# A change to a kernel

A Trainium2 kernel in raw Bass. Each change is traced through the code before it is run; then its result is given, and at the end why.

## The inputs

From the reference program:

~~~python
kernel_name = 'mk_lm_tower_d1_tok_ids1024_r4_e821d6'
~~~

The reference program's inputs, by name, type and shape:

~~~text
x: int32 [8, 512]
L0_tok_codebook: float32 [2048, 256]
L0_tok_W1: float32 [256, 1024]
L0_tok_b1: float32 [1024]
L0_tok_W2: float32 [1024, 256]
L0_tok_b2: float32 [256]
L0_attn_Wq: float32 [128, 1024]
L0_attn_Wk: float32 [128, 256]
L0_attn_Wv: float32 [128, 256]
L0_attn_Wo: float32 [1024, 256]
L0_attn_q_phase_angle: float32 [16]
L0_attn_alibi_log_slopes: float32 [16]
L0_ffn_U1: float32 [256, 64]
L0_ffn_V1: float32 [64, 1024]
L0_ffn_b1: float32 [1024]
L0_ffn_U2: float32 [1024, 64]
L0_ffn_V2: float32 [64, 256]
L0_ffn_b2: float32 [256]
~~~

## The kernel

This version passes the check below. Parts that the changes do not touch are left out, as marked.

~~~python
import concourse.bass as bass
from concourse import mybir
from contextlib import ExitStack
F32 = mybir.dt.float32
F32R = mybir.dt.float32r
I32 = mybir.dt.int32
U32 = mybir.dt.uint32
ALU = mybir.AluOpType
ACT = mybir.ActivationFunctionType
P = 128
ROWS, DIM, HID = 2048, 256, 1024
B, T = 8, 512
NT = T // P
HEADS, D, KVH = 16, 64, 4
REP = HEADS // KVH
PAIRS = HEADS // 2
RANK, FF = 64, 1024
KD = DIM // P
KH = HID // P
KF = FF // P
EPS = 1e-5
TRI = T * (NT + 1) // 2
ROW = DIM + P + KVH * D
MASKED = 1e30
LEAST_SLOPE = 1e-10
Q_AT = {3: 0, 0: 512, 2: 640, 1: 1024}
K_AT = {0: 0, 1: 512, 3: 896, 2: 1024}
Q_ORDER = (3, 2, 0, 1)
UNITS = ((3,), (2, 0), (1,))
UNIT_AT = {3: 0, 2: 0, 0: 384, 1: 0}
UNIT_OF = {3: 0, 2: 1, 0: 1, 1: 2}
UNIT_DONE = (1, 3, 4)
def lm_tower(nc, x, codebook, W1, b1, W2, b2, Wq, Wk, Wv, Wo, angle, log_slope, U1, V1, c1, U2, V2, c2, out):
    table = nc.dram_tensor("token_table", (ROWS, ROW), F32, kind="Internal").ap()
    early_rows = nc.dram_tensor("early_rows", (ROWS, DIM + P), F32, kind="Internal").ap()
    early_values = nc.dram_tensor("early_values", (ROWS, KVH * D), F32, kind="Internal").ap()
    with ExitStack() as ctx:
        def sem(name):
            return ctx.enter_context(nc.semaphore(name))
        def sb(name, shape, dt=F32):
            return ctx.enter_context(nc.sbuf_tensor(name, shape, dt))
        ident = sb("ident", [P, P])
        causal = sb("causal", [P, TRI])
        slope = sb("slope", [P, HEADS])
# ... lines 45 to 59 left out
        scratch = sb("scratch", [P, T])
        tokens = [scratch[:, t * P:(t + 1) * P] for t in range(NT)]
        vals = xn
        ps = ctx.enter_context(nc.psum_tensor("ps", [P, 8 * 512], F32))
        def bank(n):
            return ps[:, n * 512:(n + 1) * 512]
        with ExitStack() as part:
# ... lines 67 to 69 left out
def token_table(nc, part, env):
    g = env
    bank, ident, causal, slope = g["bank"], g["ident"], g["causal"], g["slope"]
    def sem(name):
        return part.enter_context(nc.semaphore(name))
    def sb(name, shape, dt=F32):
        return part.enter_context(nc.sbuf_tensor(name, shape, dt))
    CH = 512
    NC = ROWS // CH
    STEPS = NC * KH
    BEHIND, HID_RING = 2, 4
    w1_f, w2_f = sb("w1_f", [P, KD, HID]), sb("w2_f", [P, KH, DIM])
    w1_hi, w1_lo = sb("w1_hi", [P, KD, HID], F32R), sb("w1_lo", [P, KD, HID], F32R)
# ... lines 83 to 87 left out
    ang, turns_i, turns = sb("ang", [P, HEADS]), sb("turns_i", [P, HEADS], I32), sb("turns", [P, HEADS])
    sin_t, half, cos_t, inv = sb("sin_t", [P, HEADS]), sb("half", [P, HEADS]), sb("cos_t", [P, HEADS]), sb("inv", [P, HEADS])
    ls = sb("ls", [P, HEADS])
# ... lines 91 to 95 left out
    made = sb("made", [P, NT, DIM + P])
    row_stats, row_mv = sb("row_stats", [P, NT, 6]), sb("row_mv", [P, NT, 2])
    var, guess, tmp, power = (sb("row_var", [P, NT]), sb("row_guess", [P, NT]), sb("row_tmp", [P, NT]),
                              sb("row_power", [P, NT]))
    tok_hi, tok_lo, wv_hi, wv_lo, tokens, vals = (g["tok_hi"], g["tok_lo"], g["wv_hi"], g["wv_lo"], g["tokens"],
                                                  g["vals"])
    w1_in, w2_in = [sem(f"w1_in{k}") for k in range(KD)], [sem(f"w2_in{k}") for k in range(4)]
    rows_in, b_in = [sem(f"rows_in{n}") for n in range(2)], sem("b_in")
    ang_in, wq_in, rest_in, idx_in, early_in = sem("ang_in"), sem("wq_in"), sem("rest_in"), sem("idx_in"), sem("early_in")
    w1_high, w1_low, w2_high, w2_low, wv_low = (sem("w1_high"), sem("w1_low"), sem("w2_high"), sem("w2_low"),
                                                sem("wv_low"))
    ident_done, pool_step, v_step, trig_in, trig_out = (sem("ident_done"), sem("pool_step"), sem("v_step"),
                                                        sem("trig_in"), sem("trig_out"))
# ... lines 109 to 112 left out
    row_half, row_kept = sem("row_half"), sem("row_kept")
# ... lines 114 to 117 left out
    def hid_bank(n):
        return bank(n % 2)
    def ct_bank(k):
        return bank(2 + k)
    def row_bank(t):
        return bank(4 + t)[:, 0:DIM]
    def twice(t, n):
        return t.rearrange("p (n d) -> p n d", n=n).unsqueeze(2).broadcast_to([P, n, 2, D])
    flat = lambda t: t[:, :, :].rearrange("p a b -> p (a b)")
    halves = {6: (wv_hi, wv_lo, wv_f[:, :]),
              7: (g["wk_hi"][:, :, :, :], g["wk_lo"][:, :, :, :], twice(wk_f[:, :], KVH)),
              8: (g["u1_hi"][:, :, :, :], g["u1_lo"][:, :, :, :], twice(flat(u1_f), KD)),
              9: (g["v1_hi"][:, :], g["v1_lo"][:, :], v1_f[:, :]),
              10: (g["v2_hi"][:, :], g["v2_lo"][:, :], v2_f[:, :]),
              11: (g["wo_hi"][:, 0:4, :], g["wo_lo"][:, 0:4, :], wo_f[:, 0:4, :]),
              12: (g["wo_hi"][:, 4:8, :], g["wo_lo"][:, 4:8, :], wo_f[:, 4:8, :])}
    TURN_AT, VALUES_AT = 5, 7
    with nc.Block() as block:
        @block.sync
        def _(sp):
            def load_rows(i):
                if i >= 2:
                    sp.wait_ge(ct_full, KD * (i - 1))
                sp.dma_start(rows[:, i % 2, :, :], g["codebook"][i * CH:(i + 1) * CH, :].rearrange("(t p) n -> p t n", p=P))\
                    .then_inc(rows_in[i % 2], 16)
            load_rows(0)
            for k in range(KD):
                sp.dma_start(w1_f[:, k, :], g["W1"][k * P:(k + 1) * P, :]).then_inc(w1_in[k], 16)
                if k == 0:
                    sp.dma_start(b1_col[:, :], g["b1"].rearrange("(k p) -> p k", p=P), allow_slow_non_contiguous=True)\
                        .then_inc(b_in, 16)
            for k in range(4):
                sp.dma_start(w2_f[:, 2 * k:2 * k + 2, :], g["W2"][2 * k * P:(2 * k + 2) * P, :]
                             .rearrange("(k p) n -> p k n", p=P)).then_inc(w2_in[k], 16)
            sp.dma_start(b2_row[:, :], g["b2"].partition_broadcast(P)).then_inc(b_in, 16)
            for i in range(1, NC):
                load_rows(i)
            for i in range(NC):
                of_chunk = lambda t: t[i * CH:(i + 1) * CH, :].rearrange("(t p) n -> p t n", p=P)
                sp.wait_ge(pos_normed, i + 1)
                sp.dma_start(of_chunk(g["early_rows"]), made[:, :, :]).then_inc(early_in, 16)
                sp.dma_start(of_chunk(g["table"])[:, :, 0:DIM + P], made[:, :, :]).then_inc(g["left_in"], 16)
                if i < NC - 1:
                    sp.wait_ge(v_kept, 2 * i + 2)
                    sp.dma_start(of_chunk(g["early_values"]), vals[:, :, :]).then_inc(g["values_in"], 16)
                    sp.dma_start(of_chunk(g["table"])[:, :, DIM + P:ROW], vals[:, :, :]).then_inc(g["right_in"], 16)
            sp.wait_ge(idx_in, 16)
            sp.wait_ge(early_in, 16 * NC)
        @block.gpsimd
        def _(pool):
            steps = [0]
            def step(ins):
                steps[0] += 1
                ins.then_inc(pool_step, 1)
                pool.wait_ge(pool_step, steps[0])
            step(pool.memset(ident[:, :], 0.0))
            pool.affine_select(out=ident[:, :], in_=ident[:, :], compare_op=ALU.not_equal, fill=1.0, base=0,
                               pattern=[[-1, P]], channel_multiplier=1).then_inc(ident_done, 1)
            pool.dma_start(ang[:, :], g["angle"].partition_broadcast(P)).then_inc(ang_in, 16)
            pool.dma_start(ls[:, :], g["log_slope"].partition_broadcast(P)).then_inc(ang_in, 16)
            step(pool.iota(key_i, pattern=[[1, T]], base=0, channel_multiplier=0))
            for q in range(NT):
                n = P * (q + 1)
                step(pool.tensor_copy(causal[:, Q_AT[q]:Q_AT[q] + n], key_i[:, 0:n]))
                step(pool.affine_select(out=causal[:, Q_AT[q]:Q_AT[q] + n], in_=causal[:, Q_AT[q]:Q_AT[q] + n],
                                        compare_op=ALU.is_ge, fill=MASKED, base=P * q, pattern=[[-1, n]],
                                        channel_multiplier=1))
            pool.memset(power[:, :], -0.5).then_inc(half_set, 1)
            pool.wait_ge(w1_in[KD - 1], 16)
            pool.dma_start(wq_f[:, :], g["Wq"]).then_inc(wq_in, 16)
            pool.dma_start(wk_f[:, :], g["Wk"]).then_inc(rest_in, 16)
            pool.dma_start(wv_f[:, :], g["Wv"]).then_inc(rest_in, 16)
            pool.dma_start(u1_f[:, :, :], g["U1"].rearrange("(k p) n -> p k n", p=P)).then_inc(rest_in, 16)
            pool.dma_start(v1_f[0:RANK, :], g["V1"]).then_inc(rest_in, 16)
            pool.dma_start(v1_f[RANK:P, :], g["V1"]).then_inc(rest_in, 16)
            pool.dma_start(g["u2"][:, :, :], g["U2"].rearrange("(k p) n -> p k n", p=P)).then_inc(rest_in, 16)
            pool.dma_start(v2_f[0:RANK, :], g["V2"]).then_inc(rest_in, 16)
            pool.dma_start(v2_f[RANK:P, :], g["V2"]).then_inc(rest_in, 16)
            pool.dma_start(wo_f[:, :, :], g["Wo"].rearrange("(k p) n -> p k n", p=P)).then_inc(rest_in, 16)
            pool.dma_start(g["c1_col"][:, :], g["c1"].rearrange("(k p) -> p k", p=P), allow_slow_non_contiguous=True).then_inc(rest_in, 16)
            pool.dma_start(g["c2_row"][:, :], g["c2"].partition_broadcast(P)).then_inc(rest_in, 16)
            pool.dma_start(g["idx"][:, :, :], g["x"].rearrange("b (t p) -> p b t", p=P),
                           allow_slow_non_contiguous=True).then_inc(idx_in, 16)
            pool.wait_ge(half_set, 1)
            for i in range(NC):
                pool.wait_ge(var_done, i + 1)
                pool.tensor_tensor(guess[:, :], var[:, :], power[:, :], ALU.pow).then_inc(guess_done, 1)
        @block.scalar
        def _(act):
            def ct_highs(i):
                for k in range(KD):
                    act.wait_ge(ct_full, KD * i + k + 1)
                    if i >= 2:
                        act.wait_ge(hid_full, KH * (i - 1))
                    act.activation(ct_hi[:, i % 2, k, :], ct_bank(k), ACT.Copy).then_inc(ct_high, 1)
            def tok_highs(i):
                act.wait_ge(tok_full, i + 1)
                if i >= 1:
                    act.wait_ge(v_full, 2 * i)
                act.activation(tok_hi, ct_bank(0), ACT.Copy).then_inc(tok_high, 1)
            def keep_values(i):
                if i >= 1:
                    act.wait_ge(g["values_in"], 16 * i)
                    act.wait_ge(g["right_in"], 16 * i)
                for n in range(2):
                    act.wait_ge(v_full, 2 * i + n + 1)
                    act.activation(vals[:, 2 * n:2 * n + 2, :], ct_bank(1 - n).rearrange("p (t c) -> p t c", t=2),
                                   ACT.Copy).then_inc(v_kept, 1)
            ct_highs(0)
            for k in range(KD):
                act.wait_ge(w1_in[k], 16)
                act.activation(w1_hi[:, k, :], w1_f[:, k, :], ACT.Copy).then_inc(w1_high, 1)
            act.wait_ge(trig_in, 1)
            act.activation(sin_t[:, :], ang[:, :], ACT.Sin).then_inc(trig_out, 1)
            act.activation(half[:, :], ang[:, :], ACT.Sin, scale=0.5).then_inc(trig_out, 1)
            act.activation(slope[:, :], ls[:, :], ACT.Exp).then_inc(trig_out, 1)
            for n in range(STEPS):
                i, m = divmod(n, KH)
                if n < 4:
                    act.wait_ge(w2_in[n], 16)
                    act.activation(w2_hi[:, 2 * n:2 * n + 2, :], w2_f[:, 2 * n:2 * n + 2, :], ACT.Copy).then_inc(w2_high, 1)
                if n == 0:
                    act.wait_ge(b_in, 32)
                act.wait_ge(hid_full, n + 1)
                if n >= 2:
                    act.wait_ge(hid_low, n - 1)
                act.activation(hid[:, n % 2, :], hid_bank(n), ACT.Gelu_apprx_tanh, bias=b1_col[:, m:m + 1])\
                    .then_inc(hid_made, 1)
                if n >= HID_RING:
                    act.wait_ge(hid_used, n - HID_RING + 1)
                act.wait_ge(hid_made, n + 1)
                act.activation(hid_hi[:, n % HID_RING, :], hid[:, n % 2, :], ACT.Copy).then_inc(hid_high, 1)
                if m == 3 and i + 1 < NC:
                    ct_highs(i + 1)
                if i >= 1 and m == TURN_AT:
                    tok_highs(i - 1)
                if i >= 1 and m == VALUES_AT:
                    keep_values(i - 1)
                if n in halves:
                    hi, _, full = halves[n]
                    act.wait_ge(rest_in, 16 * 11)
                    act.activation(hi, full, ACT.Copy).then_inc(rest_high, 1)
        @block.vector
        def _(dve):
            steps = [0]
            def step(ins):
                steps[0] += 1
                ins.then_inc(v_step, 1)
                dve.wait_ge(v_step, steps[0])
            def ct_lows(i):
                for k in range(KD):
                    dve.wait_ge(ct_high, KD * i + k + 1)
                    dve.tensor_tensor(ct_lo[:, i % 2, k, :], ct_bank(k), ct_hi[:, i % 2, k, :].bitcast(F32), ALU.subtract)\
                        .then_inc(ct_low, 1)
            def keep_rows(i):
                for n in range(2):
                    if i >= 1:
                        dve.wait_ge(early_in, 16 * i)
                        dve.wait_ge(g["left_in"], 16 * i)
                    if n == 0:
                        dve.wait_ge(row_half, i + 1)
                    else:
                        dve.wait_ge(hid_used, KH * (i + 1))
                    both = g["ps"][:, (4 + 2 * n) * 512:(6 + 2 * n) * 512].rearrange("p (t c) -> p t c", t=2)[:, :, 0:DIM]
                    dve.tensor_tensor(made[:, 2 * n:2 * n + 2, 0:DIM], both,
                                      b2_row[:, :].unsqueeze(1).broadcast_to([P, 2, DIM]), ALU.add).then_inc(row_kept, 1)
            def norm_front(i):
                dve.wait_ge(row_kept, 2 * i + 2)
                if i >= 1:
                    dve.wait_ge(guess_done, i)
                for t in range(NT):
                    ins = dve.bn_stats(row_stats[:, t, :], made[:, t, 0:DIM])
                step(ins)
                for t in range(NT):
                    ins = dve.bn_aggr(row_mv[:, t, :], row_stats[:, t, :])
                step(ins)
                dve.tensor_scalar(var[:, :], row_mv[:, :, 1], EPS, None, ALU.add).then_inc(var_done, 1)
# ... lines 295 to 310 left out
            def tok_lows(i):
                dve.wait_ge(tok_high, i + 1)
                dve.tensor_tensor(tok_lo, ct_bank(0), tok_hi.bitcast(F32), ALU.subtract).then_inc(tok_low, 1)
            pairs = lambda t, e: t[:, :].rearrange("p (h d e) -> p h d e", h=HEADS, e=2)[:, :, :, e]
            wide = lambda t: t[:, :].unsqueeze(2).broadcast_to([P, HEADS, D // 2])
            ct_lows(0)
            dve.wait_ge(ang_in, 32)
            step(dve.tensor_scalar(turns_i[:, :], ang[:, :], 0.15915494309189535, None, ALU.mult))
            step(dve.tensor_copy(turns[:, :], turns_i[:, :]))
            for part_of_turn in (6.28125, 1.93500518798828125e-3, 3.01991598e-7):
                step(dve.scalar_tensor_tensor(ang[:, :], turns[:, :], -part_of_turn, ang[:, :], ALU.mult, ALU.add))
            dve.tensor_scalar(ang[:, :], ang[:, :], 3.1415925, -3.1415925, ALU.min, ALU.max).then_inc(trig_in, 1)
            for k in range(KD):
                dve.wait_ge(w1_high, k + 1)
                dve.tensor_tensor(w1_lo[:, k, :], w1_f[:, k, :], w1_hi[:, k, :].bitcast(F32), ALU.subtract)\
                    .then_inc(w1_low, 1)
            for n in range(STEPS):
                i, m = divmod(n, KH)
                if n < 4:
# ... lines 330 to 336 left out
                dve.tensor_tensor(hid_lo[:, n % HID_RING, :], hid[:, n % 2, :], hid_hi[:, n % HID_RING, :].bitcast(F32),
                                  ALU.subtract).then_inc(hid_low, 1)
                if i >= 1 and m == BEHIND - 1:
                    keep_rows(i - 1)
# ... lines 341 to 385 left out
        def _(pe):
            def turn_rows(i):
                pe.wait_ge(rows_in[i % 2], 16 * (i // 2 + 1))
                if i >= 1:
                    pe.wait_ge(ct_low, KD * i)
                if i >= 3:
                    pe.wait_ge(v_kept, 2 * (i - 2))
                for k in range(KD):
                    for t in range(NT):
                        mm = pe.transpose(ct_bank(k)[:, t * P:(t + 1) * P], rows[:, i % 2, t, k * P:(k + 1) * P], ident[:, :])
                    mm.then_inc(ct_full, 1)
            def first_product(n):
                i, m = divmod(n, KH)
                if m == 0:
                    pe.wait_ge(ct_low, KD * (i + 1))
                if n >= 2:
                    pe.wait_ge(hid_made, n - 1)
                cols = slice(m * P, (m + 1) * P)
                for k in range(KD):
                    if n == 0:
                        pe.wait_ge(w1_low, k + 1)
                    pe.matmul(hid_bank(n), w1_hi[:, k, cols], ct_hi[:, i % 2, k, :], start=k == 0, stop=False)
                    pe.matmul(hid_bank(n), w1_lo[:, k, cols], ct_hi[:, i % 2, k, :], start=False, stop=False)
                    mm = pe.matmul(hid_bank(n), w1_hi[:, k, cols], ct_lo[:, i % 2, k, :], start=False, stop=k == KD - 1)
                mm.then_inc(hid_full, 1)
            def second_product(n):
# ... lines 412 to 415 left out
                for t in range(NT):
                    if m == 0 and i >= 1:
                        pe.wait_ge(row_kept, 2 * (i - 1) + t // 2 + 1)
                    at = slice(t * P, (t + 1) * P)
                    hi, lo = hid_hi[:, n % HID_RING, at], hid_lo[:, n % HID_RING, at]
# ... lines 421 to 426 left out
            def turn_tokens(i):
                pe.wait_ge(tok_normed, i + 1)
                pe.wait_ge(ct_low, KD * min(i + 3, NC))
                for t in range(NT):
                    mm = pe.transpose(ct_bank(0)[:, t * P:(t + 1) * P], tokens[t], ident[:, :])
                mm.then_inc(tok_full, 1)
            def make_values(i):
                pe.wait_ge(tok_low, i + 1)
                pe.wait_ge(wv_low, 1)
                for t in range(NT):
                    dst = ct_bank(1 - t // 2)[:, t % 2 * DIM:(t % 2 + 1) * DIM]
                    at = slice(t * P, (t + 1) * P)
                    pe.matmul(dst, tok_hi[:, at], wv_hi, start=True, stop=False)
                    pe.matmul(dst, tok_lo[:, at], wv_hi, start=False, stop=False)
                    mm = pe.matmul(dst, tok_hi[:, at], wv_lo, start=False, stop=True)
                    if t % 2 == 1:
                        mm.then_inc(v_full, 1)
# ... lines 444 to 456 left out
ALL = B * HEADS
SLOTS = ALL + HEADS
O_RING = 10
FF_RING = 4
LAG = 2
P_RING = LAG + 1
def first(s):
    i, j = divmod(s, HEADS)
    out = []
    if s % 2 == 0 and s // 2 + 1 < ALL // 2:
        out.append(("q", s // 2 + 1, 0))
    if s % 4 == 1 and (s + 3) // 4 < ALL // REP:
        out.append(("k", (s + 3) // 4, 0))
    if i + 1 < B and j == 7:
        out.append(("x", i + 1, 0))
    return out
def second(s):
    i, j = divmod(s, HEADS)
    out = []
    if i >= 1:
        b = i - 1
        if b < B - 1 and 1 + LAG <= j < 1 + LAG + NT:
            out.append(("w", b, j - 1 - LAG))
        if s == ALL + 1 + LAG:
            out += [("w", b, 0), ("w", b, 1)]
        if j == 8 + LAG:
            out += [("y", b, 0), ("y", b, 1)]
        if j == 9 + LAG:
            out.append(("u", b, 0))
        if j == 10 + LAG:
            out += [("f", b, 0), ("f", b, 1), ("f", b, 2), ("f", b, 3), ("g", b, 0), ("g", b, 1), ("f", b, 4), ("f", b, 5),
                    ("g", b, 2), ("g", b, 3), ("f", b, 6), ("f", b, 7)] + [("g", b, m) for m in range(4, KF)]
        if j == 13 + LAG:
            out += [("d", b, 0), ("d", b, 1)]
    return out
def two_banks():
    out = []
    for s in range(SLOTS):
        out += [("s", s, j) for j in range(len(UNITS))] * (s < ALL)
        out += [use for use in second(s) if use[0] == "f"]
        out += [("W", B - 1, m) for m in range(2)] * (s == ALL - 1)
    return out
RING = two_banks()
RING_NO = {use: n for n, use in enumerate(RING)}
def layer(nc, part, env):
    g = env
    ident, causal, slope, bank, idx = g["ident"], g["causal"], g["slope"], g["bank"], g["idx"]
    def sem(name):
        return part.enter_context(nc.semaphore(name))
    def sb(name, shape, dt=F32):
        return part.enter_context(nc.sbuf_tensor(name, shape, dt))
# ... lines 508 to 521 left out
    turned_sb = sb("turned_sb", [P, 2, TRI])
    o_hi, o_lo = sb("o_hi", [P, O_RING, T], F32R), sb("o_lo", [P, O_RING, T], F32R)
    rank_both = sb("rank_both", [P, T], F32R)
    ff = sb("ff", [P, FF_RING, T])
    z_hi, z_lo = y_hi[:, 0, :], y_lo[:, 0, :]
    turn_ps = g["ps"][:, 2 * 512:2 * 512 + TRI]
    o_bank, a_bank, c_bank = bank(5), bank(6), bank(7)
    y_bank = (c_bank, a_bank)
    start, rows_in, stored = sem("start"), sem("rows_in"), sem("stored")
    first_values_in = sem("first_values_in")
    tok_full, tok_high, tok_low, last_full, last_kept = (sem("last_tok_full"), sem("last_tok_high"), sem("last_tok_low"),
                                                         sem("last_full"), sem("last_kept"))
    v_step = sem("v_step")
# ... lines 535 to 550 left out
    every = [("k", 0, 0)] + [use for s in range(SLOTS) for use in first(s) + second(s)]
    def a_of(*use):
        return home.get(use, a_bank)
    before = {}
# ... lines 555 to 563 left out
    def d_bank(n, m):
        return a_bank if n == B - 1 and m == 1 else c_bank
    def last_w(m):
        return bank(RING_NO["W", B - 1, m] % 2)
# ... lines 568 to 570 left out
    def value_bank(n):
        return bank(3 - n)
    with nc.Block() as block:
        @block.sync
        def _(sp):
            sp.wait_ge(last_kept, 2)
            sp.dma_start(g["early_values"][last, :].rearrange("(t p) n -> p t n", p=P), vals[:, :, :])\
                .then_inc(g["values_in"], 16)
            sp.dma_start(g["table"][last, DIM + P:ROW].rearrange("(t p) n -> p t n", p=P), vals[:, :, :])\
                .then_inc(g["right_in"], 16)
            for b in range(B - 1):
                sp.wait_ge(d_added, 2 * b + 2)
                sp.dma_start(g["out"][b:b + 1, :, :].rearrange("a (t p) n -> p (a t) n", p=P), h[:, b % 3, :, :])\
                    .then_inc(stored, 16)
            for n in range(2):
                sp.wait_ge(d_added, 2 * (B - 1) + n + 1)
                sp.dma_start(g["out"][B - 1:B, 2 * n * P:(2 * n + 2) * P, :].rearrange("a (t p) n -> p (a t) n", p=P),
                             h[:, (B - 1) % 3, 2 * n:2 * n + 2, :]).then_inc(stored, 16)
            sp.wait_ge(stored, 16 * (B + 1))
        @block.gpsimd
        def _(pool):
            def gather(b):
                if b >= 3:
                    pool.wait_ge(stored, 16 * (b - 2))
                if b == 1:
                    pool.wait_ge(g["left_in"], 16 * ROWS // T)
                    pool.wait_ge(g["right_in"], 16 * ROWS // T)
                for t in range(NT):
                    pool.indirect_dma_start(out=token_rows[:, b % 3, t, :], out_offset=None, in_=g["table"],
                                            in_offset=bass.IndirectOffsetOnAxis(ap=idx[:, b, t:t + 1].bitcast(U32), axis=0),
                                            bounds_check=ROWS - 1).then_inc(rows_in, 16)
            def root(name):
                pool.wait_ge(var_done, norm_no[name])
                pool.tensor_tensor(guess[:, :], var[:, :], minus_half[:, :], ALU.pow).then_inc(guess_done, 1)
            def normalize(s):
                pool.wait_ge(recip_done, s + 1)
                for q in Q_ORDER:
                    at = probs[:, s % P_RING, Q_AT[q]:Q_AT[q] + P * (q + 1)]
                    ins = pool.tensor_scalar(at, at, recip[:, s % P_RING, q:q + 1], None, ALU.mult)
                ins.then_inc(normed, 1)
            def gather_first(columns, src, signal):
                for t in range(NT):
                    pool.indirect_dma_start(out=token_rows[:, 0, t, columns], out_offset=None, in_=src,
                                            in_offset=bass.IndirectOffsetOnAxis(ap=idx[:, 0, t:t + 1].bitcast(U32), axis=0),
                                            bounds_check=ROWS - 1).then_inc(signal, 16)
            pool.memset(minus_half[:, :], -0.5).then_inc(start, 1)
            gather_first(slice(0, DIM + P), g["early_rows"], rows_in)
            pool.wait_ge(g["values_in"], 16 * ROWS // T)
            gather_first(slice(DIM + P, ROW), g["early_values"], first_values_in)
            pool.wait_ge(start, 1)
            for s in range(SLOTS):
                i, j = divmod(s, HEADS)
                if 1 <= s <= ALL:
                    normalize(s - 1)
                if i + 1 < B and j == 1:
                    gather(i + 1)
                if i >= 1 and j == 5 + LAG:
                    root(("y", i - 1))
                if i >= 1 and j == 8 + LAG:
                    b = i - 1
                    pool.wait_ge(xn_done, norm_no["y", b])
                    pool.tensor_tensor(h[:, b % 3, :, :], h[:, b % 3, :, :],
                                       g["c2_row"][:, :].unsqueeze(1).broadcast_to([P, NT, DIM]), ALU.add)\
                        .then_inc(c2_added, 1)
        @block.scalar
        def _(act):
            def exps(s, m):
                q = Q_ORDER[m]
                act.wait_ge(biased, NT * s + m + 1)
                at = probs[:, s % P_RING, Q_AT[q]:Q_AT[q] + P * (q + 1)]
                act.activation(at, at, ACT.Exp, bias=least[:, s % P_RING, q:q + 1], scale=-1.0,
                               accum_out=sums[:, s % P_RING, q:q + 1]).then_inc(exped, 1)
            def move(s):
                act.wait_ge(turned, s + 1)
                if s >= 2:
                    act.wait_ge(valued, s - 1)
                act.activation(turned_sb[:, s % 2, :], turn_ps, ACT.Copy).then_inc(moved, 1)
            def high(kind, n, m):
                if kind == "q":
# ... lines 650 to 656 left out
                if kind == "k":
                    act.wait_ge(k_full, n + 1)
                    if n >= 2:
                        act.wait_ge(scored, len(UNITS) * REP * (n - 1))
                    act.activation(k_hi[:, n % 2, :], a_bank, ACT.Copy).then_inc(k_high, 1)
                if kind == "x":
                    act.wait_ge(x_full, n + 1)
                    act.activation(pos_hi[:, n % 2, :], a_of("x", n, m), ACT.Copy).then_inc(x_high, 1)
                if kind == "y":
                    act.wait_ge(y_full, KD * n + m + 1)
                    if m == 0 and n >= 1:
                        act.wait_ge(d_full, 2 * n)
                    act.activation(y_hi[:, m, :], y_bank[m], ACT.Copy).then_inc(y_high, 1)
                if kind == "u":
                    act.wait_ge(u_full, n + 1)
                    act.activation(rank_both[:, :], c_bank, ACT.Copy).then_inc(u_high, 1)
                if kind == "f":
                    e = KF * n + m
# ... lines 675 to 679 left out
                if kind == "g" and m == KF - 1:
                    act.wait_ge(ff_used, KF * (n + 1))
                    act.activation(z_hi, c_bank, ACT.Copy).then_inc(z_high, 1)
            def o_part(p):
                act.wait_ge(valued, 2 * p + 2)
                if p >= O_RING:
                    act.wait_ge(w_full, NT * ((p - O_RING) // PAIRS + 1))
                act.activation(o_hi[:, p % O_RING, :], o_bank, ACT.Copy).then_inc(o_high, 1)
            act.wait_ge(tok_full, 1)
            act.activation(tok_hi, bank(2), ACT.Copy).then_inc(tok_high, 1)
            for n in range(2):
                act.wait_ge(last_full, n + 1)
# ... lines 692 to 710 left out
        def _(dve):
            done = [0]
            def step(ins):
                done[0] += 1
                ins.then_inc(v_step, 1)
            def stepped():
                dve.wait_ge(v_step, done[0])
            def norm_front(name):
                src = h[:, name[1] % 3, :, :]
                dve.wait_ge(h_added, NT * (name[1] + 1))
                for t in range(NT):
                    ins = dve.bn_stats(stats[:, t, :], src[:, t, :])
                step(ins)
                stepped()
                for t in range(NT):
                    ins = dve.bn_aggr(mv[:, t, :], stats[:, t, :])
                step(ins)
                stepped()
                dve.tensor_scalar(var[:, :], mv[:, :, 1], EPS, None, ALU.add).then_inc(var_done, 1)
# ... lines 730 to 746 left out
            def least_of(s, m):
                q = Q_ORDER[m]
                at = slice(Q_AT[q], Q_AT[q] + P * (q + 1))
                unit = RING_NO["s", s, UNIT_OF[q]]
                if s >= P_RING:
                    dve.wait_ge(turned, s - P_RING + 1)
                dve.wait_ge(scored, len(UNITS) * s + UNIT_OF[q] + 1)
                dve.tensor_tensor_reduce(out=probs[:, s % P_RING, at],
                                         in0=bank(unit % 2)[:, UNIT_AT[q]:UNIT_AT[q] + P * (q + 1)],
                                         in1=causal[:, at], scale=slope[:, s % HEADS:s % HEADS + 1], scalar=3e38,
                                         op0=ALU.add, op1=ALU.min, accum_out=least[:, s % P_RING, q:q + 1]).then_inc(biased, 1)
            def invert(s):
                dve.wait_ge(exped, NT * (s + 1))
                step(dve.tensor_scalar(recip[:, s % P_RING, :], sums[:, s % P_RING, :], 1.0, None, ALU.add))
                stepped()
                dve.reciprocal(recip[:, s % P_RING, :], recip[:, s % P_RING, :]).then_inc(recip_done, 1)
            def low(kind, n, m):
                if kind == "q":
                    for e in range(2):
                        s = 2 * n + e
                        at, to = slice(e * D, (e + 1) * D), slice((1 - e) * D, (2 - e) * D)
                        dve.wait_ge(q_high, s + 1)
                        dve.tensor_tensor(q_both[to, s % 4, :], a_of("q", n, 0)[at, :], q_both[at, s % 4, :].bitcast(F32),
                                          ALU.subtract).then_inc(q_low, 1)
                if kind == "k":
                    dve.wait_ge(k_high, n + 1)
                    dve.tensor_tensor(k_lo[:, n % 2, :], a_bank, k_hi[:, n % 2, :].bitcast(F32), ALU.subtract)\
                        .then_inc(k_low, 1)
                if kind == "x":
                    dve.wait_ge(x_high, n + 1)
                    dve.tensor_tensor(pos_lo[:, n % 2, :], a_of("x", n, m), pos_hi[:, n % 2, :].bitcast(F32), ALU.subtract)\
                        .then_inc(x_low, 1)
                if kind == "w" and n == B - 1:
                    dve.wait_ge(w_full, NT * n + 2 * m + 2)
                    two = h[:, n % 3, 2 * m:2 * m + 2, :]
                    dve.tensor_tensor(two, last_w(m).rearrange("p (t n) -> p t n", t=2), two, ALU.add).then_inc(h_added, 2)
                elif kind == "w":
                    dve.wait_ge(w_full, NT * n + m + 1)
                    dve.tensor_tensor(h[:, n % 3, m, :], c_bank[:, 0:DIM], h[:, n % 3, m, :], ALU.add).then_inc(h_added, 1)
                if kind == "y":
                    dve.wait_ge(y_high, KD * n + m + 1)
                    dve.tensor_tensor(y_lo[:, m, :], y_bank[m], y_hi[:, m, :].bitcast(F32), ALU.subtract).then_inc(y_low, 1)
                if kind == "u":
                    dve.wait_ge(u_high, n + 1)
                    dve.tensor_tensor(rank_both[D:P, :], c_bank[D:P, :], rank_both[D:P, :].bitcast(F32), ALU.subtract)\
                        .then_inc(u_low, 1)
                if kind == "g" and m == KF - 1:
                    dve.wait_ge(z_high, n + 1)
                    dve.tensor_tensor(z_lo, c_bank, z_hi.bitcast(F32), ALU.subtract).then_inc(z_low, 1)
                if kind == "d":
                    dve.wait_ge(c2_added, n + 1)
                    dve.wait_ge(d_full, 2 * n + m + 1)
                    two = h[:, n % 3, 2 * m:2 * m + 2, :]
                    dve.tensor_tensor(two, d_bank(n, m).rearrange("p (t n) -> p t n", t=2), two, ALU.add).then_inc(d_added, 1)
            def o_rest(p):
                dve.wait_ge(o_high, p + 1)
                dve.tensor_tensor(o_lo[:, p % O_RING, :], o_bank, o_hi[:, p % O_RING, :].bitcast(F32), ALU.subtract)\
                    .then_inc(o_low, 1)
            dve.wait_ge(start, 1)
            dve.wait_ge(tok_high, 1)
            dve.tensor_tensor(tok_lo, bank(2), tok_hi.bitcast(F32), ALU.subtract).then_inc(tok_low, 1)
            for use in opening:
                low(*use)
            for s in range(SLOTS):
# ... lines 811 to 814 left out
                    least_of(s, 0)
                    least_of(s, 1)
                    least_of(s, 2)
                for use in first(s):
                    low(*use)
                if s < ALL:
                    least_of(s, 3)
                if (s - LAG) % 2 == 0 and 2 + LAG <= s <= ALL + LAG:
                    o_rest((s - 2 - LAG) // 2)
                for use in second(s):
                    low(*use)
                if i >= 1 and j == 5 + LAG:
                    norm_front(("y", i - 1))
                if i >= 1 and j == 7 + LAG:
                    norm_back(("y", i - 1))
        @block.tensor
        def _(pe):
            def opened(use):
                if use in before:
                    kind, n, m = before[use]
                    over, count = emptied[kind](n, m)
                    pe.wait_ge(over, count)
            def ring_opened(use):
                if RING_NO[use] >= 2:
                    kind, n, m = RING[RING_NO[use] - 2]
                    if kind == "s":
                        pe.wait_ge(biased, NT * n + UNIT_DONE[m])
                    elif kind == "W":
                        pe.wait_ge(h_added, NT * n + 2 * m + 2)
                    else:
                        pe.wait_ge(ff_made, KF * n + m + 1)
            def three(dst, pairs):
                parts = [x for (wh, wl), (xh, xl) in pairs for x in ((wh, xh), (wl, xh), (wh, xl))]
                for n, (w, x) in enumerate(parts):
                    mm = pe.matmul(dst, w, x, start=n == 0, stop=n == len(parts) - 1)
                return mm
            def both(w, n):
                return w[:, n, :, :].rearrange("p a d -> p (a d)")
            def turn_rows(dst, src):
                for t in range(NT):
                    mm = pe.transpose(dst[:, t * P:(t + 1) * P], src[:, t, :], ident[:, :])
                return mm
            def last_products(t, pairs):
                tok = slice(t * P, (t + 1) * P)
                dst = last_w(t // 2)[:, (t % 2) * DIM:(t % 2 + 1) * DIM]
                for e in pairs:
                    slot = (PAIRS * (B - 1) + e) % O_RING
                    pe.matmul(dst, o_hi[:, slot, tok], g["wo_hi"][:, e, :], start=e == 0 and t % 2 == 0, stop=False,
                              skip_group_check=True)
                    pe.matmul(dst, o_lo[:, slot, tok], g["wo_hi"][:, e, :], start=False, stop=False, skip_group_check=True)
                    mm = pe.matmul(dst, o_hi[:, slot, tok], g["wo_lo"][:, e, :], start=False, stop=e == PAIRS - 1,
                                   skip_group_check=True)
                return mm
            def last_ahead(t):
                if t % 2 == 0:
                    ring_opened(("W", B - 1, t // 2))
                pe.wait_ge(o_low, PAIRS * B - 2)
                last_products(t, range(PAIRS - 2))
            def product(kind, n, m):
# ... lines 874 to 886 left out
                    three(a_bank, [((both(g["wk_hi"], c), both(g["wk_lo"], c)), (pos_hi[:, b % 2, :], pos_lo[:, b % 2, :]))])\
                        .then_inc(k_full, 1)
                if kind == "x":
                    pe.wait_ge(rows_in, 16 * NT * (n + 1))
                    turn_rows(a_of("x", n, m), pos[:, n % 3, :, :]).then_inc(x_full, 1)
                if kind == "w" and n == B - 1:
                    pe.wait_ge(o_low, PAIRS * (n + 1))
# ... lines 894 to 904 left out
                if kind == "u":
                    pe.wait_ge(y_low, KD * (n + 1))
                    three(c_bank, [((both(g["u1_hi"], k), both(g["u1_lo"], k)), (y_hi[:, k, :], y_lo[:, k, :]))
                                   for k in range(KD)]).then_inc(u_full, 1)
                if kind == "f":
                    pe.wait_ge(u_low, n + 1)
                    cols = slice(m * P, (m + 1) * P)
                    dst = bank(RING_NO[kind, n, m] % 2)
                    pe.matmul(dst, g["v1_hi"][:, cols], rank_both[:, :], start=True, stop=False)
                    pe.matmul(dst, g["v1_lo"][:, cols], rank_both[:, :], start=False, stop=True).then_inc(ff_full, 1)
                if kind == "g":
                    e = KF * n + m
# ... lines 917 to 940 left out
            def turn(s):
                pe.wait_ge(normed, s + 1)
                if s >= 1:
                    pe.wait_ge(moved, s)
                else:
                    pe.wait_ge(last_kept, 2)
                for k in range(NT):
                    for q in range(k, NT):
                        mm = pe.transpose(turn_ps[:, K_AT[k] + P * (q - k):K_AT[k] + P * (q - k + 1)],
                                          probs[:, s % P_RING, Q_AT[q] + P * k:Q_AT[q] + P * (k + 1)], ident[:, :])
                mm.then_inc(turned, 1)
            def values(s):
                b, n = divmod(s, HEADS)
                if s == 0:
                    pe.wait_ge(first_values_in, 16 * NT)
                elif n == 0:
                    pe.wait_ge(rows_in, 16 * NT * (b + 1))
                if s >= 2:
                    pe.wait_ge(o_low, s // 2)
                pe.wait_ge(moved, s + 2)
# ... lines 961 to 1001 left out
_INS = ["x", "L0_tok_codebook", "L0_tok_W1", "L0_tok_b1", "L0_tok_W2", "L0_tok_b2", "L0_attn_Wq", "L0_attn_Wk",
        "L0_attn_Wv", "L0_attn_Wo", "L0_attn_q_phase_angle", "L0_attn_alibi_log_slopes", "L0_ffn_U1", "L0_ffn_V1",
        "L0_ffn_b1", "L0_ffn_U2", "L0_ffn_V2", "L0_ffn_b2"]
_OUT = ((B, T, DIM), "float32")
def kernel(**inputs):
# ... lines 1007 to 1012 left out
    for name in _INS:
        a = _np.ascontiguousarray(inputs[name])
        arrays[f"in_{name}_dram"] = a
        args.append(nc.dram_tensor(f"in_{name}_dram", a.shape, _mybir.dt.from_np(a.dtype), kind="ExternalInput").ap())
    shape, dtype = _OUT
    args.append(nc.dram_tensor("out_dram", shape, _mybir.dt.from_np(_np.dtype(dtype)), kind="ExternalOutput").ap())
# ... lines 1019 to 1022 left out
~~~

## The check

Each version is built for the chip and then run in the instruction-level simulator with its race detector on. The run must end, and the outputs must be finite and agree with the reference within bounds. A version can fail by a data race, a semaphore race, a deadlock, NaN or inf, wrong values, a read of memory that it has not written, or a refusal by the build. The simulator fills memory that was never written with NaN and refuses most reads of bytes that still belong to an earlier tile.

## Change 1, to the kernel above

~~~diff
--- before.py
+++ after.py
@@ -60,6 +60,7 @@
         scratch = sb("scratch", [P, T])
         tokens = [scratch[:, t * P:(t + 1) * P] for t in range(NT)]
         vals = xn
+        spare = sb("spare", [P, 1])
         ps = ctx.enter_context(nc.psum_tensor("ps", [P, 8 * 512], F32))
         def bank(n):
             return ps[:, n * 512:(n + 1) * 512]
@@ -99,7 +100,7 @@
                               sb("row_power", [P, NT]))
     tok_hi, tok_lo, wv_hi, wv_lo, tokens, vals = (g["tok_hi"], g["tok_lo"], g["wv_hi"], g["wv_lo"], g["tokens"],
                                                   g["vals"])
-    w1_in, w2_in = [sem(f"w1_in{k}") for k in range(KD)], [sem(f"w2_in{k}") for k in range(4)]
+    w1_in, w2_in = [sem(f"w1_in{k}") for k in range(2 * KD)], [sem(f"w2_in{k}") for k in range(4)]
     rows_in, b_in = [sem(f"rows_in{n}") for n in range(2)], sem("b_in")
     ang_in, wq_in, rest_in, idx_in, early_in = sem("ang_in"), sem("wq_in"), sem("rest_in"), sem("idx_in"), sem("early_in")
     w1_high, w1_low, w2_high, w2_low, wv_low = (sem("w1_high"), sem("w1_low"), sem("w2_high"), sem("w2_low"),
@@ -123,6 +124,8 @@
         return bank(4 + t)[:, 0:DIM]
     def twice(t, n):
         return t.rearrange("p (n d) -> p n d", n=n).unsqueeze(2).broadcast_to([P, n, 2, D])
+    def w1_part(n):
+        return n % KD, slice(n // KD * HID // 2, (n // KD + 1) * HID // 2)
     flat = lambda t: t[:, :, :].rearrange("p a b -> p (a b)")
     halves = {6: (wv_hi, wv_lo, wv_f[:, :]),
               7: (g["wk_hi"][:, :, :, :], g["wk_lo"][:, :, :, :], twice(wk_f[:, :], KVH)),
@@ -131,7 +134,7 @@
               10: (g["v2_hi"][:, :], g["v2_lo"][:, :], v2_f[:, :]),
               11: (g["wo_hi"][:, 0:4, :], g["wo_lo"][:, 0:4, :], wo_f[:, 0:4, :]),
               12: (g["wo_hi"][:, 4:8, :], g["wo_lo"][:, 4:8, :], wo_f[:, 4:8, :])}
-    TURN_AT, VALUES_AT = 5, 7
+    TURN_AT, VALUES_AT = 6, 7
     with nc.Block() as block:
         @block.sync
         def _(sp):
@@ -141,9 +144,10 @@
                 sp.dma_start(rows[:, i % 2, :, :], g["codebook"][i * CH:(i + 1) * CH, :].rearrange("(t p) n -> p t n", p=P))\
                     .then_inc(rows_in[i % 2], 16)
             load_rows(0)
-            for k in range(KD):
-                sp.dma_start(w1_f[:, k, :], g["W1"][k * P:(k + 1) * P, :]).then_inc(w1_in[k], 16)
-                if k == 0:
+            for n in range(2 * KD):
+                k, cols = w1_part(n)
+                sp.dma_start(w1_f[:, k, cols], g["W1"][k * P:(k + 1) * P, cols]).then_inc(w1_in[n], 16)
+                if n == 1:
                     sp.dma_start(b1_col[:, :], g["b1"].rearrange("(k p) -> p k", p=P), allow_slow_non_contiguous=True)\
                         .then_inc(b_in, 16)
             for k in range(4):
@@ -154,15 +158,17 @@
                 load_rows(i)
             for i in range(NC):
                 of_chunk = lambda t: t[i * CH:(i + 1) * CH, :].rearrange("(t p) n -> p t n", p=P)
+                sp.wait_ge(row_kept, 2 * i + 2)
+                sp.dma_start(of_chunk(g["early_rows"])[:, :, 0:DIM], made[:, :, 0:DIM]).then_inc(early_in, 16)
                 sp.wait_ge(pos_normed, i + 1)
-                sp.dma_start(of_chunk(g["early_rows"]), made[:, :, :]).then_inc(early_in, 16)
+                sp.dma_start(of_chunk(g["early_rows"])[:, :, DIM:DIM + P], made[:, :, DIM:DIM + P]).then_inc(early_in, 16)
                 sp.dma_start(of_chunk(g["table"])[:, :, 0:DIM + P], made[:, :, :]).then_inc(g["left_in"], 16)
                 if i < NC - 1:
                     sp.wait_ge(v_kept, 2 * i + 2)
                     sp.dma_start(of_chunk(g["early_values"]), vals[:, :, :]).then_inc(g["values_in"], 16)
                     sp.dma_start(of_chunk(g["table"])[:, :, DIM + P:ROW], vals[:, :, :]).then_inc(g["right_in"], 16)
             sp.wait_ge(idx_in, 16)
-            sp.wait_ge(early_in, 16 * NC)
+            sp.wait_ge(early_in, 32 * NC)
         @block.gpsimd
         def _(pool):
             steps = [0]
@@ -183,7 +189,7 @@
                                         compare_op=ALU.is_ge, fill=MASKED, base=P * q, pattern=[[-1, n]],
                                         channel_multiplier=1))
             pool.memset(power[:, :], -0.5).then_inc(half_set, 1)
-            pool.wait_ge(w1_in[KD - 1], 16)
+            pool.wait_ge(w1_in[2 * KD - 1], 16)
             pool.dma_start(wq_f[:, :], g["Wq"]).then_inc(wq_in, 16)
             pool.dma_start(wk_f[:, :], g["Wk"]).then_inc(rest_in, 16)
             pool.dma_start(wv_f[:, :], g["Wv"]).then_inc(rest_in, 16)
@@ -224,15 +230,17 @@
                     act.activation(vals[:, 2 * n:2 * n + 2, :], ct_bank(1 - n).rearrange("p (t c) -> p t c", t=2),
                                    ACT.Copy).then_inc(v_kept, 1)
             ct_highs(0)
-            for k in range(KD):
-                act.wait_ge(w1_in[k], 16)
-                act.activation(w1_hi[:, k, :], w1_f[:, k, :], ACT.Copy).then_inc(w1_high, 1)
-            act.wait_ge(trig_in, 1)
-            act.activation(sin_t[:, :], ang[:, :], ACT.Sin).then_inc(trig_out, 1)
-            act.activation(half[:, :], ang[:, :], ACT.Sin, scale=0.5).then_inc(trig_out, 1)
-            act.activation(slope[:, :], ls[:, :], ACT.Exp).then_inc(trig_out, 1)
+            for n in range(2 * KD):
+                k, cols = w1_part(n)
+                act.wait_ge(w1_in[n], 16)
+                act.activation(w1_hi[:, k, cols], w1_f[:, k, cols], ACT.Copy).then_inc(w1_high, 1)
             for n in range(STEPS):
                 i, m = divmod(n, KH)
+                if n == 5:
+                    act.wait_ge(trig_in, 1)
+                    act.activation(sin_t[:, :], ang[:, :], ACT.Sin).then_inc(trig_out, 1)
+                    act.activation(half[:, :], ang[:, :], ACT.Sin, scale=0.5).then_inc(trig_out, 1)
+                    act.activation(slope[:, :], ls[:, :], ACT.Exp).then_inc(trig_out, 1)
                 if n < 4:
                     act.wait_ge(w2_in[n], 16)
                     act.activation(w2_hi[:, 2 * n:2 * n + 2, :], w2_f[:, 2 * n:2 * n + 2, :], ACT.Copy).then_inc(w2_high, 1)
@@ -272,7 +280,7 @@
             def keep_rows(i):
                 for n in range(2):
                     if i >= 1:
-                        dve.wait_ge(early_in, 16 * i)
+                        dve.wait_ge(early_in, 32 * i)
                         dve.wait_ge(g["left_in"], 16 * i)
                     if n == 0:
                         dve.wait_ge(row_half, i + 1)
@@ -314,16 +322,17 @@
             pairs = lambda t, e: t[:, :].rearrange("p (h d e) -> p h d e", h=HEADS, e=2)[:, :, :, e]
             wide = lambda t: t[:, :].unsqueeze(2).broadcast_to([P, HEADS, D // 2])
             ct_lows(0)
+            for n in range(2 * KD):
+                k, cols = w1_part(n)
+                dve.wait_ge(w1_high, n + 1)
+                dve.tensor_tensor(w1_lo[:, k, cols], w1_f[:, k, cols], w1_hi[:, k, cols].bitcast(F32), ALU.subtract)\
+                    .then_inc(w1_low, 1)
             dve.wait_ge(ang_in, 32)
             step(dve.tensor_scalar(turns_i[:, :], ang[:, :], 0.15915494309189535, None, ALU.mult))
             step(dve.tensor_copy(turns[:, :], turns_i[:, :]))
             for part_of_turn in (6.28125, 1.93500518798828125e-3, 3.01991598e-7):
                 step(dve.scalar_tensor_tensor(ang[:, :], turns[:, :], -part_of_turn, ang[:, :], ALU.mult, ALU.add))
             dve.tensor_scalar(ang[:, :], ang[:, :], 3.1415925, -3.1415925, ALU.min, ALU.max).then_inc(trig_in, 1)
-            for k in range(KD):
-                dve.wait_ge(w1_high, k + 1)
-                dve.tensor_tensor(w1_lo[:, k, :], w1_f[:, k, :], w1_hi[:, k, :].bitcast(F32), ALU.subtract)\
-                    .then_inc(w1_low, 1)
             for n in range(STEPS):
                 i, m = divmod(n, KH)
                 if n < 4:
@@ -402,8 +411,8 @@
                     pe.wait_ge(hid_made, n - 1)
                 cols = slice(m * P, (m + 1) * P)
                 for k in range(KD):
-                    if n == 0:
-                        pe.wait_ge(w1_low, k + 1)
+                    if n == 0 or n == KH // 2:
+                        pe.wait_ge(w1_low, n // (KH // 2) * KD + k + 1)
                     pe.matmul(hid_bank(n), w1_hi[:, k, cols], ct_hi[:, i % 2, k, :], start=k == 0, stop=False)
                     pe.matmul(hid_bank(n), w1_lo[:, k, cols], ct_hi[:, i % 2, k, :], start=False, stop=False)
                     mm = pe.matmul(hid_bank(n), w1_hi[:, k, cols], ct_lo[:, i % 2, k, :], start=False, stop=k == KD - 1)
@@ -460,19 +469,23 @@
 FF_RING = 4
 LAG = 2
 P_RING = LAG + 1
-def first(s):
-    i, j = divmod(s, HEADS)
+EARLY = 2
+def queries_and_keys(s):
     out = []
     if s % 2 == 0 and s // 2 + 1 < ALL // 2:
         out.append(("q", s // 2 + 1, 0))
     if s % 4 == 1 and (s + 3) // 4 < ALL // REP:
         out.append(("k", (s + 3) // 4, 0))
+    return out
+def first(s):
+    i, j = divmod(s, HEADS)
+    out = [] if s < EARLY else queries_and_keys(s)
     if i + 1 < B and j == 7:
         out.append(("x", i + 1, 0))
     return out
 def second(s):
     i, j = divmod(s, HEADS)
-    out = []
+    out = queries_and_keys(s) if s < EARLY else []
     if i >= 1:
         b = i - 1
         if b < B - 1 and 1 + LAG <= j < 1 + LAG + NT:
@@ -522,6 +535,7 @@
     turned_sb = sb("turned_sb", [P, 2, TRI])
     o_hi, o_lo = sb("o_hi", [P, O_RING, T], F32R), sb("o_lo", [P, O_RING, T], F32R)
     rank_both = sb("rank_both", [P, T], F32R)
+    spare = g["spare"]
     ff = sb("ff", [P, FF_RING, T])
     z_hi, z_lo = y_hi[:, 0, :], y_lo[:, 0, :]
     turn_ps = g["ps"][:, 2 * 512:2 * 512 + TRI]
@@ -617,12 +631,13 @@
             gather_first(slice(0, DIM + P), g["early_rows"], rows_in)
             pool.wait_ge(g["values_in"], 16 * ROWS // T)
             gather_first(slice(DIM + P, ROW), g["early_values"], first_values_in)
+            gather(1)
             pool.wait_ge(start, 1)
             for s in range(SLOTS):
                 i, j = divmod(s, HEADS)
                 if 1 <= s <= ALL:
                     normalize(s - 1)
-                if i + 1 < B and j == 1:
+                if i >= 1 and i + 1 < B and j == 1:
                     gather(i + 1)
                 if i >= 1 and j == 5 + LAG:
                     root(("y", i - 1))
@@ -685,6 +700,7 @@
                 if p >= O_RING:
                     act.wait_ge(w_full, NT * ((p - O_RING) // PAIRS + 1))
                 act.activation(o_hi[:, p % O_RING, :], o_bank, ACT.Copy).then_inc(o_high, 1)
+            act.activation(spare[:, :], ident[:, 0:1], ACT.Exp)
             act.wait_ge(tok_full, 1)
             act.activation(tok_hi, bank(2), ACT.Copy).then_inc(tok_high, 1)
             for n in range(2):
@@ -815,6 +831,9 @@
                     least_of(s, 0)
                     least_of(s, 1)
                     least_of(s, 2)
+                if 1 <= s <= EARLY:
+                    for use in queries_and_keys(s - 1):
+                        low(*use)
                 for use in first(s):
                     low(*use)
                 if s < ALL:
@@ -822,7 +841,8 @@
                 if (s - LAG) % 2 == 0 and 2 + LAG <= s <= ALL + LAG:
                     o_rest((s - 2 - LAG) // 2)
                 for use in second(s):
-                    low(*use)
+                    if s >= EARLY:
+                        low(*use)
                 if i >= 1 and j == 5 + LAG:
                     norm_front(("y", i - 1))
                 if i >= 1 and j == 7 + LAG:
~~~

### Trace

1. The hunks, in order:
   - `spare` is a new [P,1] fp32 SBUF tensor in `lm_tower`.
   - `w1_in` grows from 2 to 4 semaphores.
   - `w1_part(n)` maps n to (k, column half).
   - `TURN_AT` goes from 5 to 6.
   - SP loads W1 in four pieces, with the b1 load after n=1.
   - SP stores `early_rows` in two DMAs per chunk, and the final wait becomes `32 * NC`.
   - The pool waits `w1_in[3]`.
   - ACT splits W1 in four, and its trig block moves to n=5.
   - `keep_rows` waits `32 * i`.
   - DVE makes `w1_lo` in four pieces, before the angle reduction.
   - PE waits `w1_low` at n=0 and n=4.
   - `EARLY = 2` moves the q/k uses of slots 0 and 1 from `first` to `second`.
   - `layer` reads `g["spare"]`.
   - `gather(1)` runs before the slot loop, and the loop's gather now needs i>=1.
   - ACT issues an extra Exp into `spare`.
   - DVE runs the lows of slots 0 and 1 one slot later.

2. `spare`: is it defined and legal? It is allocated in `lm_tower` before the left-out lines 67-69 that build the environment; how that dictionary is formed is not printed. The added `act.activation(spare[:, :], ident[:, 0:1], ACT.Exp)` reads `ident`, which the pool wrote in the previous block and which nobody rewrites. Nothing reads `spare`. Input and output are both [128,1] fp32 SBUF, which ScalarE can access. Growth is a few bytes per partition, and the total cannot be formed from the printed lines.

3. W1 pieces. `n // KD * HID // 2` gives 0, 0, 512, 512 for n=0..3, with k = 0, 1, 0, 1. Each DMA has its own semaphore, so each wait of 16 means that piece has fully landed. ACT raises `w1_high` to n+1 and DVE waits n+1. On PE, n=0 waits 1 then 2 and reads columns 0:128. Steps 1 to 3 stay below column 512. At n=4 the waits are `4 // 4 * 2 + k + 1` = 3 then 4, for columns 512:640. Later steps follow on the same queue. Every read is covered.

4. Split early store. The first DMA reads `made[:, :, 0:DIM]` after `row_kept >= 2*i+2`, when both `keep_rows` halves have finished. The second reads the position columns after `pos_normed`. Can the wait in `keep_rows(i)` at `32 * i` be met by wrong increments? For i=1, two DMAs have been issued. Chunk 1's first DMA needs `row_kept >= 4`, which comes only after that wait. So 32 can only mean both chunk 0 DMAs are complete. For i=3, 96 comes from six DMAs, and the seventh needs `row_kept >= 8`. The end wait is 128 for eight DMAs. What `norm_back` writes is left out, but its next-chunk writes follow `keep_rows` on DVE.

5. `TURN_AT = 6`. `tok_highs(i-1)` runs on ACT after `hid_high` of step m=6, and `keep_values(i-1)` at m=7. `turn_tokens(i-1)` still waits `ct_low` up to chunk i+1, and `make_values` still waits `tok_low`. The bank is reclaimed by `turn_rows(3)` through `v_kept >= 2`, which `keep_values(0)` supplies in chunk 1. The exact PE and DVE placement is left out; the printed waits still form a chain.

6. Trig at n=5. `trig_in` is raised by DVE before its step loop, so ACT's wait is met. ACT reaches n=5 once `hid_full >= 5` and `hid_low >= 3`, that is, once DVE has finished its step n=2. A DVE wait on `trig_out` placed before step 2 would close a cycle. That wait sits in left-out lines, so nothing can be said further. `slope` is written in this block and read in the next.

7. `EARLY`. `every` lists q(1) then k(1) in the same order as before. DVE at slot 1 runs `least_of(1, 0..2)` and then low of q(1), which waits `q_high`; ACT supplies that in slot 0's second part, after `exps(0, ..)` fed by slot 0's `least_of`. At slot 2, DVE runs low of k(1). Head pair 2,3 is first needed for scores of slot 2, and key group 1 for slot 4. PE's k(1) product may wait for q(1)'s lows, which need only scores of slot 1. No cycle appears in the printed lines; the PE slot order is left out.

8. `gather(1)`: destination and sources. It writes `token_rows[:, 1, ..]`, while `gather_first` writes slot 0. The table reads are guarded by `left_in >= 64` and `right_in >= 64`. The fourth `right_in` increment comes from SP in this block after `last_kept >= 2`, so the pool's wait is met without help from later pool work. The data side is ordered. The moved gather is not repeated in the loop, since i=0 is excluded there.

9. `gather(1)`: its semaphore. The pool's order is now: `gather_first(.., rows_in)` with four DMAs worth 64; wait `values_in >= 64`; four DMAs on `first_values_in`; waits on `left_in` and `right_in`; then four more DMAs, again `.then_inc(rows_in, 16)`. Did the pool ever wait for the first four to complete? No printed line does; `values_in`, `left_in` and `right_in` count SP's stores only. The consumer is `pe.wait_ge(rows_in, 16 * NT * (n + 1))`, which is `rows_in >= 64` for x(0). With the second set in flight, 128 can be reached in total, and 64 can be made of, for example, 60 from the first set and 4 from the second.

10. Does queue order rescue this? The Trainium skill's DMA page says each Pool DMA raises its semaphore by sixteen single increments from engines that finish independently, and that two DMAs in flight on one semaphore can satisfy a wait before the earlier one has landed. It also says placement on the same queue gives no completion order. So pool issue order closes nothing.

11. Does another chain place the x(0) wait before `gather(1)`? Formerly `gather(1)` stood at s=1 behind `normalize(0)`, whose `recip_done >= 1` requires `scored` for slot 0, hence x(0) already past its wait. That protection went with the move. The new chain is `last_kept` → SP store → `right_in`. `last_kept` comes from ACT after `last_full`, which needs PE's last value products. Only if PE performs x(0) before those products would the wait be ordered. PE's opening order is left out. On ACT, `tok_full`, `tok_high` and the two `last_full` copies come first in the body, and DVE runs the last `tok_lo` before its opening lows. That arrangement puts the last values before the opening products, leaving the `rows_in >= 64` wait unordered against `gather(1)`.

12. Later `rows_in` waits: x(1) at slot 7 waits 128, and `gather(2)` is issued at slot 17, behind `normalize(16)`. Those remain separated, so the only exposed wait is the first one.

13. Weighing: W1, the early stores and the deferred lows close on printed waits. The trig position and the PE opening rest on left-out lines. The strongest finding is that `gather(1)` shares `rows_in` with the unfinished first gather while PE's 64 wait may be pending. The stale read of slot 0 it permits is a consequence of the mixed increments, so the semaphore fault should be named first. The forecast is a semaphore race on `rows_in`, with a residual chance that PE's unseen opening order covers it.

Verdict before the run: it fails with a semaphore race (chance of passing: 27 in 100).

### Result

The version failed with a semaphore race.

~~~text
SemaphoreRace: Pool (I-1606) increments semaphore 151:rows_in from 64 to 80 and is not ordered after PE (I-7552)'s wait for it >= 64, which can be met by Pool (I-1579) (incremented it to 16), Pool (I-1582) (incremented it to 32), Pool (I-1585) (incremented it to 48), Pool (I-1588) (incremented it to 64) and also by Pool (I-1582) (incremented it to 32), Pool (I-1585) (incremented it to 48), Pool (I-1588) (incremented it to 64) and this update: on hardware the wait may pass after either.
~~~

## Trying a fix

Step 9 found it. Pool I-1579 to I-1588 are the four `rows_in` DMAs of `gather_first`, taking it to 64; I-1606 is the first of `gather(1)`, taking it to 80, unordered after PE I-7552's wait for 64. A repair can order `gather(1)` behind those four increments.

~~~diff
--- before.py
+++ after.py
@@ -632,4 +632,5 @@
             pool.wait_ge(g["values_in"], 16 * ROWS // T)
             gather_first(slice(DIM + P, ROW), g["early_values"], first_values_in)
+            pool.wait_ge(rows_in, 16 * NT)
             gather(1)
             pool.wait_ge(start, 1)
~~~

The pool now sees `rows_in` at 64 before it issues `gather(1)`, so all four counted increments precede the fifth and the PE wait can be met only by them. The early gather stays. The new wait needs only DMAs already issued, so it adds no cycle. `gather(2)` is still behind `normalize(16)` and the x(1) wait. The remaining risk is a second fault in the deferred lows or in left-out lines. Chance of passing: 86 in 100.

The patched version passed the check.

The run confirms that one Pool wait on `rows_in` removes the reported race and that no other fault shows in the simulator; the patched version was not run on a chip. The patch cures the fault and keeps the early `gather(1)`. It gives up the overlap of those DMAs with the first four: Pool now holds until these have landed. A semaphore of its own for the first `gather_first` should also do, if x(0) waits on it and the later counts on `rows_in` are lowered by 64.

## Why change 1 failed

An increment that a wait did not count is safe when it is ordered after the wait, or after the increments that the wait counted. The message applies that rule; the Trainium skill's DMA page agrees, saying two DMAs in flight on one semaphore can satisfy a wait before the earlier has landed. Before the change, `normalize(0)` protected these lines, since it needs slot 0's scores.

On a chip, PE could transpose position columns in slot 0 of `token_rows` that have not landed (not run).

The trace in hindsight. Steps 9 and 10 decided it and hold. Step 11 rested partly on left-out lines: the PE opening order and the origin of `last_kept` were inferred from the order on ACT and DVE. The result settles that PE's wait is not ordered before the new increments. The doubts in steps 4 to 7 about `norm_back`, the token turn, the trig position and the deferred products are settled for the simulator by the patched version, which leaves those edits in place.

To carry over. When a DMA issue is moved earlier onto a semaphore that already counts another group, check that the new increments are ordered after the wait for the earlier group, or after that group's own increments. Waits on other semaphores help only if they leave the new increments ordered after one of these.
